# A change to a kernel

A Trainium2 kernel in raw Bass. Each change is traced through the code before it is run; then its result is given, and at the end why.

## The inputs

From the reference program:

~~~python
kernel_name = 'mk_flamingo_gated_d4_seqx_r8_8a6472'
~~~

The reference program's inputs, by name, type and shape:

~~~text
x: float32 [4, 512, 128]
ctx_1024: float32 [4, 77, 128]
mask_BxSxS2_bk0: bool [4, 512, 77]
mask_Bx1x1xS2_bf1: bool [4, 1, 1, 77]
g_xattn: float32 [4]
g_ffn: float32 [4]
L0_xattn_Wq: float32 [128, 128]
L0_xattn_bq: float32 [128]
L0_xattn_Wk: float32 [128, 128]
L0_xattn_bk: float32 [128]
L0_xattn_Wv: float32 [128, 128]
L0_xattn_bv: float32 [128]
L0_xattn_Wo: float32 [128, 128]
L0_xattn_bo: float32 [128]
L0_ffn_router_w: float32 [128, 8]
L0_ffn_router_b: float32 [8]
L0_ffn_expert_w: float32 [8, 128, 128]
L0_ffn_expert_b: float32 [8, 128]
L1_xattn_Wq: float32 [128, 128]
L1_xattn_Wk: float32 [128, 128]
L1_xattn_Wv: float32 [128, 128]
L1_xattn_gq: float32 [128]
L1_xattn_bq: float32 [128]
L1_xattn_gk: float32 [128]
L1_xattn_bk: float32 [128]
L1_xattn_gv: float32 [128]
L1_xattn_bv: float32 [128]
L1_ffn_gate_w: float32 [8, 128]
L1_ffn_wg: float32 [8, 512, 128]
L1_ffn_bg: float32 [8, 512]
L1_ffn_wi: float32 [8, 512, 128]
L1_ffn_bi: float32 [8, 512]
L1_ffn_wo: float32 [8, 128, 512]
L1_ffn_bo: float32 [8, 128]
L2_xattn_Wq: float32 [128, 1024]
L2_xattn_bq: float32 [1024]
L2_xattn_Wk: float32 [128, 1024]
L2_xattn_bk: float32 [1024]
L2_xattn_Wv: float32 [128, 1024]
L2_xattn_bv: float32 [1024]
L2_xattn_Wo: float32 [1024, 128]
L2_xattn_bo: float32 [128]
L2_ffn_g1: float32 [128]
L2_ffn_Wq: float32 [128, 128]
L2_ffn_Wdkv: float32 [128, 64]
L2_ffn_Wuk: float32 [64, 128]
L2_ffn_Wuv: float32 [64, 128]
L2_ffn_Wo: float32 [128, 128]
L2_ffn_g2: float32 [128]
L2_ffn_gate_w: float32 [128, 8]
L2_ffn_w1: float32 [8, 128, 256]
L2_ffn_w2: float32 [8, 256, 128]
L3_xattn_w_q: float32 [128, 128]
L3_xattn_b_q: float32 [128]
L3_xattn_w_k: float32 [128, 128]
L3_xattn_b_k: float32 [128]
L3_xattn_w_v: float32 [128, 128]
L3_xattn_b_v: float32 [128]
L3_xattn_w_o: float32 [128, 128]
L3_xattn_b_o: float32 [128]
L3_ffn_Wp1: float32 [128, 128]
L3_ffn_bp1: float32 [128]
L3_ffn_Wp2: float32 [128, 8]
L3_ffn_bp2: float32 [8]
L3_ffn_W1: float32 [8, 128, 256]
L3_ffn_b1: float32 [8, 256]
L3_ffn_W2: float32 [8, 256, 128]
L3_ffn_b2: float32 [8, 128]
L3_ffn_Wo: float32 [128, 128]
L3_ffn_bo: float32 [128]
~~~

## The kernel

This version passes the check below. Parts that the changes do not touch are left out, as marked.

~~~python
import numpy as np
import concourse.bass as bass
from concourse import mybir
from contextlib import ExitStack
F32 = mybir.dt.float32
BF16 = mybir.dt.bfloat16
F16 = mybir.dt.float16
I32 = mybir.dt.int32
U8 = mybir.dt.uint8
ALU = mybir.AluOpType
ACT = mybir.ActivationFunctionType
AX = mybir.AxisListType
B, S, D = 4, 512, 128
KEYS = 77
H, HD = 16, 8
HD2 = 64
P = 128
TB = S // P
NT = B * TB
HK = H * KEYS
# ... lines 21 to 25 left out
E = 8
HID1 = 512
HID2 = 256
# ... lines 29 to 34 stand in the diff
TOP1, TOP2, TOP2N = 8, 19, 18
RANKS = 17
# ... lines 37 to 40 left out
EXPERT = 2 * HID1 + 2 * J1 + HID1
GATED = 2 * HID1 + 2 * J1
# ... lines 43 to 47 left out
X0, F0, X1, F1, X2, MLA, MOE, X3, F3 = range(9)
KV1 = 2
ROUNDS = {X0: 1, F0: 1, X1: 2, F1: 1, X2: 1, MLA: 2, MOE: 1, X3: 1, F3: 1}
TURNED = {X0: 1, F0: 1, X1: 2, F1: 1, X2: 1, MLA: 1, MOE: 1, X3: 1, F3: 1}
# ... lines 52 to 54 left out
TURN0 = {s: before(TURNED, s, KV1) + (KV1 if s == X1 else 0) for s in range(9)}
X_NEW = {X0: NT, F0: B + NT, X1: NT, F1: 2 * B, X2: NT, MLA: B, MOE: NT * E, X3: B + NT, F3: B}
XNEW0 = {s: 2 + sum(X_NEW[i] for i in range(s)) for s in range(10)}
# ... lines 58 to 60 left out
FOLD = {X0: 0, X1: 1, X3: 2}
WARM = {F1: 10, MLA: 18, MOE: 10, F3: 10}
# ... lines 63 to 88 stand in the diff
class Tile:
    def __init__(self, g, u, k):
# ... lines 91 to 93 left out
    def slot(self, m):
        return self.k % m
def skewed_loop(eng, steps, total, unroll):
    deep = max(lag for _, lag in steps)
    turns = (total - deep) // unroll
    t = 0
    while t < total + deep:
        if t == deep and turns > 1:
            with eng.Fori(0, turns) as g:
                for i in range(unroll):
                    for f, lag in steps:
                        f(Tile(g, unroll, t + i - lag))
            t += turns * unroll
        else:
            for f, lag in steps:
                if 0 <= t - lag < total:
                    f(Tile(None, unroll, t - lag))
            t += 1
class Chain:
    def __init__(self, eng, sem, base=0):
        self.eng, self.sem, self.base, self.k = eng, sem, base, 0
    def link(self, ins):
        self.k += 1
        ins.then_inc(self.sem, 1)
        self.eng.wait_ge(self.sem, self.base + self.k)
GROUPS = {
# ... lines 120 to 129 left out
PLACE = {}
WIDTH = {}
_at = 0
for _g, _items in GROUPS.items():
    _start = _at
    for _n, _w in _items:
        PLACE[_n] = (_at, _w)
# ... lines 137 to 143 stand in the diff
            return ctx.enter_context(nc.sbuf_tensor(name, shape, dt))
        def sem(name):
            return ctx.enter_context(nc.semaphore(name))
        W = sb("W", [P, PACKED])
        def w(name, rows=P):
            a, n = PLACE[name]
            return W[0:rows, a:a + n]
        x = sb("x", [P, NT, D])
        FT = sb("FT", [P, B * S])
        xn_s = sb("xn_s", [P, TB, D])
        xnT_s = sb("xnT_s", [P, S])
        q1_s = sb("q1_s", [P, S])
        qs = sb("qs", [P, 2, P])
# ... lines 157 to 159 left out
        VBD = sb("VBD", [P, HK])
        att = sb("att", [P, 4, HK])
        PT = sb("PT", [P, 2, NC, P])
        C = sb("C", [P, B * HK])
        U = sb("U", [P, E * EXPERT])
        mask_u8 = sb("mask_u8", [P, NT * KEYS], U8)
        mask3_u8 = sb("mask3_u8", [P, CK], U8)
        identb = sb("identb", [P, P], BF16)
# ... lines 168 to 180 left out
        w_all = sb("w_all", [P, NT, E])
# ... lines 182 to 188 left out
        G = att[:, :, :].rearrange("p a n -> p (a n)")[:, 0:12 * NT * E].rearrange("p (k t e) -> p k t e", k=12, e=E)
        xn_at = (xn_s, PT[:, 1, 4:8, :])
# ... lines 191 to 233 left out
        nb3 = C[:, 0:B * HK // 2].bitcast(BF16).rearrange("p (b n) -> p b n", b=B)
        c_s = C[:, 0:B * S]
# ... lines 236 to 249 stand in the diff
        held_at = (KBD_flat[:, 2 * PROB:2 * PROB + VCOLS], att_flat[:, 2 * PROB:2 * PROB + VCOLS])
# ... lines 251 to 257 left out
        wide = PT[:, :, 0:E, :]
        hsum = PT[:, :, E, :]
        ps = ctx.enter_context(nc.psum_tensor("ps", [P, 8, BANK], F32))
        flat = ps[:, :, :].rearrange("p b n -> p (b n)")
        ld = {g: sem(f"loaded_{g}") for g in list(GROUPS) + ["x", "f1", "moe", "mla", "f3", "rope", "m1", "m3"]}
# ... lines 263 to 266 left out
        turned, turned_sb = sem("turned"), sem("turned_copied")
        x_new = sem("x_new")
        gate_chain, exp_gate = sem("gate_chain"), sem("exp_gate")
        router_ps = sem("router_ps")
        w_ready, wT_ps, wT_sb, wb_ps = sem("w_ready"), sem("wT_ps"), sem("wT_sb"), sem("wb_ps")
# ... lines 272 to 275 left out
        kbd, vbd, vw_ps, vw_sb, vw_bo = map(sem, ("kbd_done", "vbd_done", "vw_ps", "vw_sb", "vw_bo"))
        fold_ps, fold_act, fold_dve = sem("fold_ps"), sem("fold_act"), sem("fold_dve")
        staged, scores, scores_read, rowmax, shifted = map(sem, ("q_staged", "scores", "scores_read", "rowmax", "shifted"))
        expd, rowsum, recip, probs, probsT_ps, probsT, attn_out = map(
            sem, ("exp_done", "rowsum", "recip", "probs", "probsT_ps", "probsT", "attn_out"))
        mla_ps, mla_sb, zeros_set, ones_set, mask_set = map(sem, ("mla_ps", "mla_sb", "zeros_set", "ones_set", "mask_set"))
# ... lines 282 to 288 stand in the diff
        stored, scratch_w = sem("stored"), sem("w_staged")
# ... lines 290 to 295 left out
        gi_ps, silu1, gated1, out_ps, out_sb = sem("gi_ps"), sem("silu1"), sem("gated1"), sem("out_ps"), sem("out_sb")
# ... lines 297 to 303 stand in the diff
            return LAYER[s] * NT
        def wait(eng, sm, value):
            if isinstance(value, int) and value <= 0:
                return
            eng.wait_ge(sm, value)
# ... lines 309 to 314 left out
        def cols(b, n=S):
            return bass.ds(b * n, n)
# ... lines 317 to 336 left out
        def put(name, n):
            return NTH[name, n] + 1
        def read(name, n):
            return READS[name, n]
# ... lines 341 to 347 left out
        def _(sp):
            for sm, n in CREDITS:
                sp.sem_inc(sm, n)
            def load(dst, src, g):
                sp.dma_start(dst, src).then_inc(ld[g], 16)
# ... lines 353 to 363 left out
            sp.wait_ge(rows_set, 2)
            sp.dma_start(normed1.rearrange("(t p) d -> p t d", p=P), xn1[:, :, :]).then_inc(xn_out, 16)
            for r in range(SENT):
                sp.wait_ge(sent[r], 16 * len(range(r, SLOTS, SENT)))
            for b in range(B):
                for a in range(K2):
                    rows = bass.ds(a * NT * P + b * S, S)
                    sp.dma_start(back[a][:, b * TB:(b + 1) * TB, :],
# ... lines 372 to 378 stand in the diff
            for b in range(B):
                sp.wait_ge(x_new, XNEW0[F3] + b + 1)
                sp.dma_start(out[b * S:(b + 1) * S, :].rearrange("(t p) d -> p t d", p=P),
                             x[:, b * TB:(b + 1) * TB, :]).then_inc(stored, 16)
            sp.wait_ge(stored, 16 * B)
        @block.tensor
        def _(pe):
            mm = pe.matmul
            ident = w("ident")
# ... lines 388 to 392 left out
            def turn(nth, rounds, rows=P, s=None, b=0):
# ... lines 394 to 396 left out
                bank = 7 if s is None else turn_bank(s, b)
                for i in range(TB):
                    src = xn1[:, b * TB + i, 0:D] if s == F1 else xn_at[nth % 2][0:rows, i, :]
# ... lines 400 to 500 left out
                def score(t):
                    pe.wait_ge(staged, t.n + n0 + 1)
                    if s in (X1, X2):
                        pe.wait_ge(scores_read, t.n + (LAYER[s] - 1) * NT + 1)
                    else:
                        pe.wait_ge(shifted, t.n + n0 + 1)
                    causal = s == X2 and t.k % TB == 0
                    if s == X2:
                        for c in range(3):
                            a, z = c * BANK, min((c + 1) * BANK, HK)
                            m = mm(flat[:, a:z], qs[:, t.slot(2), :], batch(KBD, t.group)[:, a:z],
                                   start=True, stop=not causal)
                            if causal:
                                m = mm(flat[:, a:z], identb[:, :], cmaskb[:, a:z], start=False, stop=True)
                    else:
                        for g in range(RG):
                            rows = slice(32 * g, 32 * g + 32)
                            m = mm(ps[:, g, 0:GK], qs[rows, t.slot(2), :], batch(KBG, t.group)[rows, :],
                                   start=True, stop=s != X3)
                        if s == X3:
                            for g in range(RG):
                                m = mm(ps[:, g, 0:GK], identb[:, :], batch(nb3, t.group)[:, g * GK:(g + 1) * GK],
                                       start=False, stop=True)
                    m.then_inc(scores, 1)
# ... lines 525 to 602 left out
            def routed():
# ... lines 604 to 622 left out
                def down(j):
# ... lines 624 to 627 left out
                    for c in range(J1):
                        pe.wait_ge(gated1, j * J1 + c + 1)
                        at = GATED + c * D
# ... lines 631 to 641 left out
            def q0(b):
                turned_copied(X0, b)
                mm(ps[:, 6, :], w("0wq"), xnT_s[:, :], start=True, stop=True).then_inc(q_ps, 1)
# ... lines 645 to 647 left out
            pe.wait_ge(ld["b"], 16)
# ... lines 649 to 661 stand in the diff
                for i in range(TB):
                    t = mm(ps[:, 3 + b, i * D:(i + 1) * D], xnT_s[:, i * P:(i + 1) * P], w("1wq"), start=True, stop=True)
# ... lines 664 to 675 left out
            pe.wait_ge(ld["d"], 16)
            def latents(b):
# ... lines 678 to 686 stand in the diff
                    pe.wait_ge(extra_read, read(*last))
# ... lines 688 to 711 stand in the diff
                        t = pe.transpose(bank[:, block_of(i)], oT[:, block_of(i)], ident)
                elif name == "mix":
                    for i in range(TB):
                        t = pe.transpose(bank[:, block_of(i)], o_s[:, n * TB + i, :], ident)
                else:
# ... lines 717 to 738 stand in the diff
                if j == 0:
                    if n % 4 == 0:
                        pe.wait_ge(extra_read, read("values", b))
                    if m == 0:
                        wait(pe, oT_sb, u)
                    pe.wait_ge(diag_set, WAYS * (n + 1))
                for g in range(WAYS):
                    at = j * VROW + (4 * c + g) * 4 * VE + m * 2 * VE
                    t = mm(ps[32 * g:32 * g + 32, 6, j * P:S], held_at[b % 2][:, at:at + 32],
                           probabilities(n, g)[:, j * S:j * S + S - j * P],
                           start=(m == 0 and j == 0), stop=(m == 1 and j == TB - 1))
                if j == TB - 1:
                    t.then_inc(pv_ps, 1)
# ... lines 752 to 766 stand in the diff
            keys_values(X3)
            def rotate(b):
# ... lines 769 to 771 left out
                mm(ps[:, 3 + b % 3, :], w("rot"), FT[:, b * S:(b + 1) * S], start=True, stop=True).then_inc(rot_ps, 1)
# ... lines 773 to 810 left out
        def _(act):
# ... lines 812 to 878 left out
                def exponent(t):
                    act.wait_ge(shifted, t.n + n0 + 2)
                    act.wait_ge(probsT_ps, t.n * 3 + 3 * n0 + 3)
                    go(att[:, 2 + t.slot(2), :], att[:, t.slot(2), :], ACT.Exp, scale=scale).then_inc(expd, 1)
# ... lines 883 to 911 left out
            def routed():
# ... lines 913 to 917 left out
                def swish(j):
# ... lines 919 to 921 left out
                    for c in range(J1):
# ... lines 923 to 925 left out
                        go(sg1[:, k, c * P:(c + 1) * P], ps[:, 2 + 2 * k, c * P:(c + 1) * P], ACT.Silu,
                           bias=chosen1[:, k, at:at + 1]).then_inc(silu1, 1)
                def weigh(j):
                    act.wait_ge(out_ps, j + 1)
                    act.wait_ge(weight_set, j + 1)
                    if j >= SENT:
                        act.wait_ge(sent[j % SENT], 16 * (j // SENT))
                    go(result[:, j % SENT, :], ps[:, 6 + j % 2, 0:D], ACT.Copy, scale=weight[:, j % RING:j % RING + 1])\
                        .then_inc(out_sb, 1)
# ... lines 935 to 942 left out
            for b in range(B):
                turned_copy(X0, b, 0, [(xnT_s[:, :], None, None)])
                act.wait_ge(q_ps, b + 1)
                go(FT[:, cols(b)], ps[:, 6, :], ACT.Identity, bias=w("0b")[:, 0:1]).then_inc(q_sb, 1)
            fold_values(X0, 1)
            act.wait_ge(q_sb, B)
            cross(X0, HD ** -0.5)
            starts(act, F0)
            for b in range(B):
# ... lines 952 to 962 stand in the diff
            fold_values(X1, 1)
            for b in range(B):
                turned_copy(X1, b, 1, [(FT[:, cols(b)], w("1gb")[:, 0:1], w("1gb")[:, 1:2])])
            act.wait_ge(turned_sb, TURN0[X1] + 2 * B + 1)
# ... lines 967 to 977 left out
            act.wait_ge(turned_sb, TURN0[X2] + B + 1)
            cross(X2, HD2 ** -0.5)
            starts(act, MLA)
            act.wait_ge(ld["d"], 16)
            for b in range(B):
# ... lines 983 to 1004 stand in the diff
                        for m in range(2):
                            a = m * 3 * VE
# ... lines 1007 to 1018 stand in the diff
                    .then_inc(kq_exp, 1)
            for k in STEPS:
                if k >= 13 and (k - 13) % 8 == 0 and (k - 13) // 8 < UNITS:
                    u = (k - 13) // 8
                    act.wait_ge(pv_ps, 2 * u + 2)
                    if u >= 1:
                        act.wait_ge(extra_ps, put("out", u - 1))
                    go(oT, ps[:, 6, :], ACT.Copy).then_inc(oT_sb, 1)
# ... lines 1027 to 1035 stand in the diff
            gate_exp(2, TOP1 + TOP2 + 12, G[:, 10, :, 0:1], G[:, 11, :, 0:1])
            hidden()
            keys_values(X3)
            for b in range(B):
                turned_copy(X3, b, 0, [(xnT_s[:, :], None, None)])
                act.wait_ge(q_ps, b + 2 * B + 1)
                go(FT[:, cols(b)], ps[:, 6, :], ACT.Identity, bias=w("3b")[:, 0:1]).then_inc(q_sb, 1)
# ... lines 1043 to 1064 left out
        def _(pool):
# ... lines 1066 to 1091 left out
            def cross(s):
                n0 = tiles_before(s)
                def normalize(t):
                    pool.wait_ge(recip, t.n + n0 + 1)
                    p = heads(att[:, 2 + t.slot(2), :])
                    tt(p, p, over_keys(ri[:, t.slot(2), :]), ALU.mult).then_inc(probs, 1)
                skewed_loop(pool, [(normalize, 0)], NT, TB)
            pool.wait_ge(ld["a"], 16)
            values_and_roots(X0)
            cross(X0)
# ... lines 1102 to 1107 stand in the diff
            roots(F1)
            pool.wait_ge(plan_chain, PLANS)
# ... lines 1110 to 1127 left out
            cross(X2)
            starts(pool, MLA)
# ... lines 1130 to 1152 stand in the diff
            for b in range(B):
                t = pool.tensor_scalar(heads(nb3[:, b, :]),
                                       mask3_u8[:, b * KEYS:(b + 1) * KEYS].unsqueeze(1).to_broadcast([P, H, KEYS]),
# ... lines 1156 to 1161 left out
        def _(dve):
            v = nc.vector
            tt, ts, stt = v.tensor_tensor, v.tensor_scalar, v.scalar_tensor_tensor
            def moments(n, src, b, rms=None, rows=P):
# ... lines 1166 to 1172 left out
                at = slice(b * TB, (b + 1) * TB)
# ... lines 1174 to 1240 left out
                def largest(t):
                    if s in (X1, X2):
                        src = heads(att[:, t.slot(2), :])
                        dve.wait_ge(scores_read, t.n + (LAYER[s] - 1) * NT + 2)
                    else:
                        src = group_scores(s)
                        dve.wait_ge(scores, t.n + n0 + 3)
                        dve.wait_ge(expd, t.n + n0 + 1)
                    top = mx[:, t.slot(2), :]
                    if s not in (X1, X2):
                        top = top.rearrange("p (g h) -> p g h", g=RG)
                    v.tensor_reduce(top, src, AX.X, ALU.max).then_inc(rowmax, 1)
# ... lines 1253 to 1376 left out
                c.link(v.tensor_tensor_scan(counts[:, 1, :], w("one").to_broadcast([P, E]), counts[:, 0, :], 0.0,
                                            ALU.mult, ALU.add))
# ... lines 1379 to 1468 left out
            def add_routed(b):
                at = slice(b * TB, (b + 1) * TB)
# ... lines 1471 to 1475 left out
            v.tensor_copy(identb[:, :], w("ident")).then_inc(bf_done, 1)
            dve.wait_ge(ld["x"], 16)
# ... lines 1478 to 1481 left out
            starts(dve, F0)
            dve.wait_ge(ld["b"], 16)
# ... lines 1484 to 1506 stand in the diff
            n0, t0 = ROUND0[X1], TURN0[X1]
# ... lines 1508 to 1553 left out
            norm_y(MLA, n0 + B, rrms)
# ... lines 1555 to 1569 stand in the diff
                    dve.wait_ge(extra_ps, put(name, n))
                    o = ps[:, 7, :].rearrange("p (i g r) -> p i g r", i=TB, g=WAYS)[:, :, :, 0:2 * VE]\
                        .rearrange("p i g (m d) -> p i g m d", m=2)
                    v.reciprocal(rec[:, :, :, :].unsqueeze(4), o[:, :, :, :, HD:VE]).then_inc(m_rec, 1)
                    dve.wait_ge(m_rec, n + 1)
                    half = o_s[:, b * TB:(b + 1) * TB, c * (D // 2):(c + 1) * (D // 2)]
                    tt(half.rearrange("p i (g m d) -> p i g m d", g=WAYS, m=2), o[:, :, :, :, 0:HD],
                       rec[:, :, :, :].unsqueeze(4).to_broadcast([P, TB, WAYS, 2, HD]), ALU.mult).then_inc(extra_read, 1)
                elif name == "write":
                    dve.wait_ge(extra_ps, put(name, n))
                    yb = y[:, tok(n, 0, TB), :]
                    tt(yb, yb, ps[:, 7, :].rearrange("p (i d) -> p i d", d=D), ALU.add)\
                        .then_inc(x_new, 1)
                    if n < B - 1:
                        dve.wait_ge(x_new, XNEW0[MLA] + n + 1)
# ... lines 1585 to 1593 stand in the diff
            moments(ROUND0[MOE] + B - 1, rows_of(y, B - 1), B - 1, rms=B + 2)
# ... lines 1595 to 1598 left out
            dve.wait_ge(ld["e"], 16)
            dve.wait_ge(ld["m3"], 16)
# ... lines 1601 to 1673 left out
def _pack(i):
    f = np.float32
    ident = np.eye(P, dtype=f)
# ... lines 1677 to 1682 left out
    two = lambda a: a.reshape(8, P, D).transpose(1, 0, 2).reshape(P, 8 * D)
    v = {
# ... lines 1685 to 1700 left out
        "step": np.tile(np.arange(NT, dtype=f) * P, (P, 1)),
# ... lines 1702 to 1719 left out
    order = [n for items in GROUPS.values() for n, _ in items]
# ... lines 1721 to 1739 stand in the diff
    inv = (f(10000.0) ** (np.arange(0, HD, 2, dtype=f) / f(HD))).astype(f)
# ... lines 1741 to 1743 left out
def kernel(**inputs):
# ... lines 1745 to 1772 left out
    args = {k: nc.dram_tensor(k, a.shape, mybir.dt.from_np(a.dtype), kind="ExternalInput").ap()
            for k, a in arrays.items()}
# ... lines 1775 to 1781 stand in the diff
~~~

## The check

Each version is built for the chip and then run in the instruction-level simulator with its race detector on. The run must end, and the outputs must be finite and agree with the reference within bounds. A version can fail by a data race, a semaphore race, a deadlock, NaN or inf, wrong values, a read of memory that it has not written, or a refusal by the build. The simulator fills memory that was never written with NaN and refuses most reads of bytes that still belong to an earlier tile. The race detector takes semaphore waits and drains, with what follows from them, as order. Queue order serves between TensorE's matmuls and transposes, except in the row-tile case below; on another engine it does not order a compute instruction's write after an earlier compute instruction's read, whatever the distance. It also counts as data races, when nothing orders them, two engines on one PSUM bank and 32-partition quadrant, reads included; two matmuls from different row tiles of one tiling mode into one bank and quadrant; and two Pool instructions in which different Q7 cores both read or both write the same 16 partitions, the cores being counted from each operand's start partition. A wait on an engine's compute instruction covers its earlier compute instructions. Most reads of SBUF or PSUM bytes last written under another tensor's name are refused, padding included.

## Change 1, to the kernel above

~~~diff
--- before.py
+++ after.py
@@ -29,6 +29,8 @@
 J1, J2 = HID1 // P, HID2 // P
 LAT = 64
 VE = HD + 1
+HALF = 4
+PIECES = 3
 BANK = 512
 NEG = -3.0e38
 SEL = HID2 + J2 + J2 * D + 1
@@ -63,26 +65,25 @@
 WARM_FOLD = 4
 EARLY = 3
 UNIT0 = 2
-UNITS, QUADS = 2 * B, 4 * B
-LEAD = 10
-WAYS = 4
+UNITS, QUADS, WAYS = 2 * B, 4 * B, 4
+LEAD = 8
+LAG = 5
 RINGS = 3
+HOLD = 4
+SIGNS = 96
+STACK = PIECES * PIECES * HD
 PROB = 3 * S + P
 VROW = H * 2 * VE
 VCOLS = TB * VROW + 2 * (16 - VE)
-def four(k):
-    n, s = divmod(k, TB)
-    first = 2 * (s // 2)
-    return n, [(g, i) for i in (2 * (s % 2), 2 * (s % 2) + 1) for g in (first, first + 1)]
 def extra(k):
-    for name, every, offset, count in (("keys", 8, -16, UNITS), ("queries", 8, -14, UNITS), ("rows", 8, -13, UNITS),
-                                       ("values", 16, -11, B), ("turn", 8, -2, UNITS), ("out", 8, 15, UNITS),
-                                       ("mix", 16, 29, B), ("write", 16, 33, B)):
+    for name, every, offset, first, count in (("keys", 16, -20, 1, B), ("queries", 16, -18, 1, B), ("values", 16, -6, 0, B),
+                                              ("turn", 4, -3, 0, QUADS), ("out", 8, 15, 0, UNITS),
+                                              ("mix", 16, 24, 0, B), ("write", 16, 27, 0, B)):
         n, rest = divmod(k - offset, every)
-        if rest == 0 and 0 <= n < count:
+        if rest == 0 and first <= n < count:
             return name, n
     return None
-STEPS = range(-16, 16 * B + 18)
+STEPS = range(-LEAD, 16 * B + 12)
 EXTRAS = [extra(k) for k in STEPS if extra(k) is not None]
 NTH = {e: n for n, e in enumerate(EXTRAS)}
 READS = {e: sum(a != "write" for a, _ in EXTRAS[:n + 1]) for n, e in enumerate(EXTRAS)}
@@ -137,7 +138,7 @@
         _at += _w
     WIDTH[_g] = (_start, _at)
 PACKED = _at
-def build(nc, x_in, packed, w_ffn1, w_moe, w_mla, w_ffn3, rope, mask1, mask3, normed1, sums1, out):
+def build(nc, x_in, packed, w_ffn1, w_moe, w_mla, split2, w_ffn3, rope, mask1, mask3, normed1, sums1, out):
     ctx = ExitStack()
     with ctx:
         def sb(name, shape, dt=F32):
@@ -236,14 +237,19 @@
         o_s = C[:, B * S:2 * B * S].rearrange("p (t d) -> p t d", d=D)
         oT_s = C[:, 2 * B * S:2 * B * S + S]
         unused = (C[:, 2 * B * S + S:2 * B * S + S + S // 2].bitcast(BF16), U[:, 8192 + S:8192 + S + S // 2].bitcast(BF16))
-        keys = U[:, 4096:4096 + 4 * 2 * S].rearrange("p (u m n) -> p u m n", u=4, m=2)
         oT = U[:, 8192:8192 + S]
-        w_q = U[:, 11264:11264 + 2 * P].rearrange("p (c n) -> p c n", c=2)
-        w_uk = U[0:LAT, 11264 + 2 * P:11264 + 4 * P].rearrange("p (c n) -> p c n", c=2)
-        key_rows = U[:, 11264 + 4 * P:11264 + 4 * P + 4]
-        qT = VBD[:, 0:2 * S].rearrange("p (u n) -> p u n", u=2)
-        qmT = (q1_s, xnT_s)
-        q_rows = xn_at
+        stack_at = (W[:, PLACE["2wqT"][0]:PLACE["2wqT"][0] + HOLD * 2 * S], U[:, 4096:4096 + HOLD * 2 * S])
+        keys, queries = (a.bitcast(BF16).rearrange("p (r g n) -> p r g n", r=HOLD, g=WAYS) for a in stack_at)
+        w_q = U[:, 11264:11264 + P]
+        w_uk = U[0:LAT, 11264 + P:11264 + 2 * P]
+        chosen_row = U[:, 11264 + 2 * P:11264 + 2 * P + WAYS]
+        spare_at = PLACE["0we"][0]
+        k_rest, q_rest = W[:, spare_at:spare_at + S], W[:, spare_at + S:spare_at + 2 * S]
+        k_pieces, q_pieces = (a.bitcast(BF16).rearrange("p (i n) -> p i n", i=PIECES)
+                              for a in (W[:, spare_at + 2 * S:spare_at + 2 * S + PIECES * S // 2], VBD[:, 0:PIECES * S // 2]))
+        negT = VBD[:, 768:768 + S // 2].bitcast(BF16)
+        nm = VBD[:, 1024:1024 + 2 * WAYS * TB].rearrange("p (a g i) -> p a g i", a=2, g=WAYS)
+        nm_pieces = VBD[:, 1056:1056 + TB * 32].bitcast(BF16).rearrange("p (a i r) -> p a i r", a=2, i=TB)
         visible = cmaskb[:, 0:2 * S].bitcast(F32)
         homes = [att_flat[:, 0:PROB], att_flat[:, PROB:2 * PROB]] + [VW_flat[:, k * PROB:(k + 1) * PROB] for k in range(3)] \
             + [KBD_flat[:, 0:PROB], KBD_flat[:, PROB:2 * PROB], PT_flat[:, 0:PROB]]
@@ -282,7 +288,13 @@
         extra_ps, extra_read = sem("extra_ps"), sem("extra_read")
         qk_ps, qk_max, kq_ps, kq_exp = map(sem, ("qk_ps", "qk_max", "kq_ps", "kq_exp"))
         diag_set, pv_ps, oT_sb, m_rec = map(sem, ("diag_set", "pv_ps", "oT_sb", "m_rec"))
-        e0_staged, e0_ps, e0_read, e0_summed = map(sem, ("e0_staged", "e0_ps", "e0_read", "e0_summed"))
+        first_ps, k_flat, q_flat, k_chain, q_chain, k_split, q_split = map(
+            sem, ("first_ps", "k_flat", "q_flat", "k_chain", "q_chain", "k_split", "q_split"))
+        k_spilled, q_spilled, rows_zero, nm_chain, nm_split, neg_set = map(
+            sem, ("k_spilled", "q_spilled", "rows_zero", "nm_chain", "nm_split", "neg_set"))
+        stacked = [sem(f"stacked{r}") for r in range(HOLD)]
+        e0_ps, e0_scaled, e0_added, e0_pair, e0_half, e0_chain = map(
+            sem, ("e0_ps", "e0_scaled", "e0_added", "e0_pair", "e0_half", "e0_chain"))
         up_ps, silu, gated, down_ps = map(sem, ("up_ps", "silu", "gated", "down_ps"))
         pol, pol_sb, sel_done, sel_chain = sem("pol"), sem("pol_sb"), sem("sel_done"), sem("sel_chain")
         h3_ps, h3_sb, r3_ps, r3_sb, o3_ps = map(sem, ("h3_ps", "h3_sb", "r3_ps", "r3_sb", "o3_ps"))
@@ -297,7 +309,7 @@
         sent = [sem(f"sent{r}") for r in range(SENT)]
         sum_made = sem("sum_made")
         summed = [sem(f"summed{b}") for b in range(B)]
-        CREDITS = [(turned, 1), (turned_sb, 1), (vw_ps, 2), (vw_sb, 1), (e0_ps, 2), (e0_read, 2), (e0_summed, 2), (up_ps, 2), (silu, 2), (down_ps, 4),
+        CREDITS = [(turned, 1), (turned_sb, 1), (vw_ps, 2), (vw_sb, 1), (up_ps, 2), (silu, 2), (down_ps, 4),
                    (x_new, 2), (scores, 2), (scores_read, 1), (shifted, 1), (expd, 2), (probs, 2), (probsT_ps, 6),
                    (probsT, 3), (attn_out, 2)]
         def tiles_before(s):
@@ -372,7 +384,32 @@
                                  sums1[rows, :].rearrange("(t p) d -> p t d", p=P)).then_inc(summed[b], 16)
             sp.wait_ge(x_new, XNEW0[X2])
             load(U[:, 0:2 * E * HID2], w_moe, "moe")
-            load(U[:, 11264:11264 + 4 * P + 4], w_mla, "mla")
+            load(U[:, 11264:11264 + 2 * P + WAYS], w_mla, "mla")
+            def spill(side, b):
+                done, pieces, out_done = ((k_split, k_pieces, k_spilled), (q_split, q_pieces, q_spilled))[side]
+                sp.wait_ge(done, b + 1)
+                sp.dma_start(split2[side, b].rearrange("i p n -> p i n"), pieces).then_inc(out_done, 16)
+            def stack(side, n):
+                b, c = divmod(n, 4)
+                sp.wait_ge((k_spilled, q_spilled)[side], 16 * (b + 1))
+                for i in range(PIECES):
+                    for j in range(PIECES):
+                        at = HD * (PIECES * i + j)
+                        src = split2[side, b, (i, j)[side], 32 * c:32 * c + 32, :].rearrange("(d g) n -> d g n", g=WAYS)
+                        sp.dma_start((keys, queries)[side][at:at + HD, n % HOLD, :, :], src)\
+                            .then_inc(stacked[n % HOLD], 16)
+            spill(1, 0)
+            spill(0, 0)
+            for n in range(QUADS):
+                if n < HOLD:
+                    sp.wait_ge(rows_zero, 2 * (n + 1))
+                else:
+                    sp.wait_ge(kq_ps, WAYS * TB * (n - HOLD + 1))
+                stack(1, n)
+                stack(0, n)
+                if n % 4 == 3 and n // 4 + 1 < B:
+                    spill(0, n // 4 + 1)
+                    spill(1, n // 4 + 1)
             sp.wait_ge(x_new, XNEW0[MOE])
             load(U[:, 11264:11264 + 2 * S], rope, "rope")
             load(U[:, 4096:4096 + E * SEL], w_ffn3, "f3")
@@ -649,13 +686,15 @@
             prepare(F0, lambda b: route(F0, b, w("0rw")))
             weighted_bias(0, w("0eb", E))
             def experts0(t):
-                pe.wait_ge(e0_staged, t.n + 1)
-                pe.wait_ge(e0_read, t.n + 1)
+                wait(pe, e0_scaled, t - 1)
+                wait(pe, e0_added, t - 1)
                 for c in range(2):
-                    m = mm(ps[:, 6 * t.slot(2) + c, :], qs[:, t.slot(2), :], w("0we")[:, c * BANK:(c + 1) * BANK],
+                    m = mm(ps[:, 6 * (t % 2) + c, :], FT[:, t * P:(t + 1) * P], w("0we")[:, c * BANK:(c + 1) * BANK],
                            start=True, stop=True)
                 m.then_inc(e0_ps, 1)
-            skewed_loop(pe, [(experts0, 0)], NT, TB)
+            pe.wait_ge(turned_sb, TURN0[F0] + B + 1)
+            for t in range(NT):
+                experts0(t)
             keys_values(X1)
             def q1(b):
                 turned_copied(X1, b)
@@ -678,9 +717,15 @@
                 turned_copied(MLA, b)
                 wait(pe, mla_sb, b)
                 mm(ps[0:LAT, 6, :], w("mwd"), FT[:, cols(b)], start=True, stop=True).then_inc(mla_ps, 1)
+                if b == 0:
+                    pe.wait_ge(ld["mla"], 16)
+                    mm(ps[:, 4, :], w_q, FT[:, cols(0)], start=True, stop=True).then_inc(first_ps, 1)
+                elif b == 1:
+                    mm(ps[:, 5, :], w_uk, c_s[0:LAT, cols(0)], start=True, stop=True).then_inc(first_ps, 1)
             prepare(MLA, latents)
-            pe.wait_ge(ld["mla"], 16)
             pe.wait_ge(mla_sb, B)
+            pe.wait_ge(k_flat, 1)
+            pe.wait_ge(q_flat, 1)
             def beside(name, n):
                 if (name, n) != EXTRAS[0]:
                     last = EXTRAS[NTH[name, n] - 1]
@@ -688,24 +733,19 @@
                     if last[0] == "write":
                         pe.wait_ge(x_new, XNEW0[MLA] + last[1] + 1)
                 bank = ps[:, 7, :]
-                b, c = divmod(n, 2)
                 block_of = lambda i: slice(i * P, (i + 1) * P)
                 if name == "keys":
-                    t = mm(bank, w_uk[:, c, :], c_s[0:LAT, cols(b)], start=True, stop=True)
+                    t = mm(bank, w_uk, c_s[0:LAT, cols(n)], start=True, stop=True)
                 elif name == "queries":
-                    t = mm(bank, w_q[:, c, :], FT[:, cols(b)], start=True, stop=True)
-                elif name == "rows":
-                    for i in range(TB):
-                        t = mm(bank[:, block_of(i)], FT[:, b * S + i * P:b * S + (i + 1) * P], w_q[:, c, :],
-                               start=True, stop=True)
+                    t = mm(bank, w_q, FT[:, cols(n)], start=True, stop=True)
                 elif name == "values":
                     for i in range(TB):
                         t = mm(bank[:, block_of(i)], c_s[0:LAT, n * S + i * P:n * S + (i + 1) * P], w("mwuv", LAT),
                                start=True, stop=True)
                 elif name == "turn":
-                    pe.wait_ge(qk_max, 2 * TB * WAYS * (n + 1))
+                    pe.wait_ge(nm_split, n + 1)
                     for i in range(TB):
-                        t = pe.transpose(bank[:, block_of(i)], q_rows[n % 2][:, i, :], ident)
+                        t = mm(ps[SIGNS:P, 7, block_of(i)], nm_pieces[:, n % 2, i, :], identb[:, :], start=True, stop=True)
                 elif name == "out":
                     pe.wait_ge(oT_sb, n + 1)
                     for i in range(TB):
@@ -717,22 +757,23 @@
                     for i in range(TB):
                         t = mm(bank[:, block_of(i)], oT_s[:, block_of(i)], w("mwo"), start=True, stop=True)
                 t.then_inc(extra_ps, 1)
-            def score(n, g, i, t):
-                u, m = divmod(n, 2)
-                rows = slice(32 * g, 32 * g + 32)
-                if t % (2 * TB * WAYS) == 0:
-                    pe.wait_ge(extra_read, read("queries", u))
+            def score(step, way):
+                n, g = divmod(step, WAYS)
+                t, i = WAYS * step + way, TB - 1 - way
+                if g == 0 and way == 0:
+                    pe.wait_ge(stacked[n % HOLD], 16 * 2 * PIECES * PIECES * (n // HOLD + 1))
                 wait(pe, qk_max, t - RINGS + 1)
-                mm(ps[:, 2 * (t % RINGS), 0:(i + 1) * P], qT[rows, u % 2, i * P:(i + 1) * P],
-                   keys[rows, u % 4, m, 0:(i + 1) * P], start=True, stop=True).then_inc(qk_ps, 1)
-            def score_by_key(n, g, j, t):
-                u, m = divmod(n, 2)
-                rows = slice(32 * g, 32 * g + 32)
-                if t % (2 * TB * WAYS) == 0:
-                    pe.wait_ge(extra_read, read("turn", u))
+                mm(ps[:, 2 * (t % RINGS), 0:(i + 1) * P], queries[0:STACK, n % HOLD, g, i * P:(i + 1) * P],
+                   keys[0:STACK, n % HOLD, g, 0:(i + 1) * P], start=True, stop=True).then_inc(qk_ps, 1)
+            def score_by_key(step, j):
+                n, g = divmod(step, WAYS)
+                t = WAYS * step + j
+                if g == 0 and j == 0:
+                    pe.wait_ge(neg_set, n + 1)
                 wait(pe, kq_exp, t - RINGS + 1)
-                mm(ps[:, 2 * (t % RINGS) + 1, 0:S - j * P], keys[rows, u % 4, m, j * P:(j + 1) * P],
-                   qmT[u % 2][rows, j * P:S], start=True, stop=True).then_inc(kq_ps, 1)
+                rows = SIGNS + PIECES * WAYS
+                mm(ps[:, 2 * (t % RINGS) + 1, 0:S - j * P], keys[0:rows, n % HOLD, g, j * P:(j + 1) * P],
+                   queries[0:rows, n % HOLD, g, j * P:S], start=True, stop=True).then_inc(kq_ps, 1)
             def weigh(n, j):
                 u, m = divmod(n, 2)
                 b, c = divmod(u, 2)
@@ -752,15 +793,23 @@
             for k in STEPS:
                 if extra(k) is not None:
                     beside(*extra(k))
-                if 0 <= k - 5 < TB * QUADS:
-                    weigh(*divmod(k - 5, TB))
-                for way in range(WAYS):
-                    if 0 <= k + LEAD < TB * QUADS:
-                        n, which = four(k + LEAD)
-                        score(n, *which[way], WAYS * (k + LEAD) + way)
-                    if 0 <= k < TB * QUADS:
-                        n, which = four(k)
-                        score_by_key(n, *which[way], WAYS * k + way)
+                ahead, now = 0 <= k + LEAD < TB * QUADS, 0 <= k < TB * QUADS
+                if ahead:
+                    score(k + LEAD, 0)
+                    score(k + LEAD, 1)
+                if 0 <= k - LAG < TB * QUADS:
+                    weigh(*divmod(k - LAG, TB))
+                if now:
+                    score_by_key(k, 0)
+                if ahead:
+                    score(k + LEAD, 2)
+                if now:
+                    score_by_key(k, 1)
+                if ahead:
+                    score(k + LEAD, 3)
+                if now:
+                    score_by_key(k, 2)
+                    score_by_key(k, 3)
             prepare(MOE, lambda b: route(MOE, b, w("mgw")))
             pe.wait_ge(ld["moe"], 16)
             experts()
@@ -952,11 +1001,17 @@
                 turned_copy(F0, b, 0, [(FT[:, cols(b)], None, None)])
             gate_exp(0, 3, G[:, 1, :, :], G[:, 2, :, :])
             copy_wT(0)
-            def stage0(t):
-                act.wait_ge(e0_ps, t.n + 1)
-                go(qs[:, t.slot(2), :], FT[:, bass.ds(t.n * P, P)], ACT.Copy).then_inc(e0_staged, 1)
-            act.wait_ge(turned_sb, TURN0[F0] + B + 1)
-            skewed_loop(act, [(stage0, 0)], NT, TB)
+            def scale0(t):
+                act.wait_ge(e0_ps, t + 1)
+                wait(act, e0_pair, t - 1)
+                wait(act, e0_half, t - 1)
+                for e in range(HALF):
+                    m = go(wide[:, t % 2, e, :], ps[:, 6 * (t % 2) + e // 4, e % 4 * D:(e % 4 + 1) * D], ACT.Copy,
+                           scale=w_all[:, t, e:e + 1])
+                m.then_inc(e0_scaled, 1)
+            act.wait_ge(w_ready, 1)
+            for t in range(NT):
+                scale0(t)
             keys_values(X1)
             for b in range(B):
                 turned_copy(X1, b, 0, [(xnT_s[:, :], None, None)])
@@ -983,22 +1038,30 @@
                 turned_copy(MLA, b, 0, [(FT[:, cols(b)], w("mg")[:, 0:1], None)])
                 act.wait_ge(mla_ps, b + 1)
                 go(c_s[0:LAT, cols(b)], ps[0:LAT, 6, :], ACT.Copy).then_inc(mla_sb, 1)
-            act.wait_ge(ld["mla"], 16)
+                if b == 0:
+                    act.wait_ge(first_ps, 1)
+                    go(q_rest, ps[:, 4, :], ACT.Copy, scale=HD ** -0.5).then_inc(q_flat, 1)
+                elif b == 1:
+                    act.wait_ge(first_ps, 2)
+                    go(k_rest, ps[:, 5, :], ACT.Copy).then_inc(k_flat, 1)
             act.wait_ge(ones_set, 4)
             def beside(name, n):
                 if name in ("out", "write"):
                     return
                 act.wait_ge(extra_ps, put(name, n))
                 bank = ps[:, 7, :]
-                by_tile = bank.rearrange("p (i d) -> p i d", d=D)
                 if name == "keys":
-                    for m in range(2):
-                        t = go(keys[:, n % 4, m, :], bank, ACT.Identity, scale=key_rows[:, m:m + 1],
-                               bias=key_rows[:, 2 + m:3 + m])
+                    act.wait_ge(k_split, n)
+                    go(k_rest, bank, ACT.Copy).then_inc(k_flat, 1)
+                    act.wait_ge(k_flat, n + 1)
+                    act.sem_inc(extra_read, 1)
+                    return
                 elif name == "queries":
-                    t = go(qT[:, n % 2, :], bank, ACT.Copy, scale=HD ** -0.5)
-                elif name == "rows":
-                    t = go(q_rows[n % 2][:, :, :], by_tile, ACT.Copy, scale=HD ** -0.5)
+                    act.wait_ge(q_split, n)
+                    go(q_rest, bank, ACT.Copy, scale=HD ** -0.5).then_inc(q_flat, 1)
+                    act.wait_ge(q_flat, n + 1)
+                    act.sem_inc(extra_read, 1)
+                    return
                 elif name == "values":
                     for i in range(TB):
                         half = held_at[n % 2][:, i * VROW:(i + 1) * VROW].rearrange("p (r k) -> p r k", k=4 * VE)
@@ -1007,12 +1070,15 @@
                             t = go(half[:, :, a:a + HD], bank[:, i * P:(i + 1) * P]
                                    .rearrange("p (r m d) -> p r m d", m=2, d=HD)[:, :, m, :], ACT.Copy)
                 elif name == "turn":
-                    t = go(qmT[n % 2][:, :], bank, ACT.Copy)
+                    wait(act, neg_set, n)
+                    t = go(negT[SIGNS:SIGNS + PIECES * WAYS, :], ps[SIGNS:SIGNS + PIECES * WAYS, 7, :], ACT.Copy)
                 else:
                     t = go(oT_s, bank, ACT.Copy)
                 t.then_inc(extra_read, 1)
-            def exponent(n, g, j, t):
-                if t % (TB * WAYS) == 0:
+            def exponent(step, j):
+                n, g = divmod(step, WAYS)
+                t = WAYS * step + j
+                if g == 0 and j == 0:
                     wait(act, pv_ps, n - 1)
                 act.wait_ge(kq_ps, t + 1)
                 go(probabilities(n, g)[:, j * S:j * S + S - j * P], ps[:, 2 * (t % RINGS) + 1, 0:S - j * P], ACT.Exp)\
@@ -1027,9 +1093,8 @@
                 if extra(k) is not None:
                     beside(*extra(k))
                 if 0 <= k < TB * QUADS:
-                    n, which = four(k)
-                    for way in range(WAYS):
-                        exponent(n, *which[way], WAYS * k + way)
+                    for j in range(TB):
+                        exponent(k, j)
             starts(act, MOE)
             for b in range(B):
                 turned_copy(MOE, b, 0, [(FT[:, cols(b)], w("mg")[:, 1:2], None)])
@@ -1102,6 +1167,16 @@
             pool.wait_ge(ld["m1"], 16)
             pool.tensor_scalar(C[:, 0:NT * KEYS], mask_u8[:, :], 1.0e9, -1.0e9, ALU.mult, ALU.add).then_inc(mneg_set, 1)
             roots(F0)
+            def sum0(t):
+                pool.wait_ge(e0_scaled, t + 1)
+                a = wide[:, t % 2, 0:HALF // 2, :]
+                tt(a, a, wide[:, t % 2, HALF // 2:HALF, :], ALU.add).then_inc(e0_pair, 1)
+                pool.wait_ge(e0_pair, t + 1)
+                if t >= 2:
+                    pool.wait_ge(x_new, XNEW0[F0] + B + t - 1)
+                tt(hsum[:, t % 2, :], wide[:, t % 2, 0, :], wide[:, t % 2, 1, :], ALU.add).then_inc(e0_half, 1)
+            for t in range(NT):
+                sum0(t)
             values_and_roots(X1)
             roots(X1, 1)
             cross(X1)
@@ -1130,23 +1205,82 @@
             roots(MLA)
             for b in range(B):
                 root(ROUND0[MLA] + B + b, b, msq, rrms)
+            pool.wait_ge(ld["mla"], 16)
+            def fill(r):
+                pool.memset(queries[:, r, :, :], 0.0).then_inc(rows_zero, 1)
+                pool.tensor_copy(keys[:, r, :, :], chosen_row.unsqueeze(2).to_broadcast([P, WAYS, S]))\
+                    .then_inc(rows_zero, 1)
+            fill(0)
+            def split(side, b, ops):
+                rest, pieces, chain, flat_set = ((k_rest, k_pieces, k_chain, k_flat), (q_rest, q_pieces, q_chain, q_flat))[side]
+                done, spilled = ((k_split, k_spilled), (q_split, q_spilled))[side]
+                for op in ops:
+                    if op == 0:
+                        pool.wait_ge(flat_set, b + 1)
+                        wait(pool, spilled, 16 * b)
+                        t = pool.tensor_copy(pieces[:, 0, :], rest)
+                    elif op == 1:
+                        t = tt(rest, rest, pieces[:, 0, :], ALU.subtract)
+                    elif op == 2:
+                        t = pool.tensor_copy(pieces[:, 1, :], rest)
+                    else:
+                        tt(pieces[:, 2, :], rest, pieces[:, 1, :], ALU.subtract).then_inc(done, 1)
+                        pool.wait_ge(done, b + 1)
+                        return
+                    t.then_inc(chain, 1)
+                    pool.wait_ge(chain, 3 * b + op + 1)
+            split(1, 0, range(4))
+            split(0, 0, range(4))
+            for r in range(1, HOLD):
+                fill(r)
             for held in held_at:
                 pool.memset(held, 0.0).then_inc(zeros_set, 1)
-            pool.wait_ge(zeros_set, 2)
+            pool.memset(nm_pieces, 0.0).then_inc(zeros_set, 1)
+            pool.wait_ge(zeros_set, 3)
             for held in held_at:
                 for m in range(2):
                     ones = held[:, 0:TB * VROW].rearrange("p (r k) -> p r k", k=4 * VE)
                     a = m * 3 * VE + HD
                     pool.memset(ones[:, :, a:a + 1], 1.0).then_inc(ones_set, 1)
+            def split_max(n):
+                pool.wait_ge(qk_max, WAYS * TB * (n + 1))
+                if n >= 2:
+                    pool.wait_ge(extra_ps, put("turn", n - 2))
+                rest = nm[:, n % 2, :, :]
+                by_head = nm_pieces[:, n % 2, :, 0:PIECES * WAYS].rearrange("p i (g k) -> p g i k", k=PIECES)
+                piece = lambda k: by_head[:, :, :, k]
+                pool.tensor_copy(piece(0), rest).then_inc(nm_chain, 1)
+                pool.wait_ge(nm_chain, 3 * n + 1)
+                tt(rest, rest, piece(0), ALU.subtract).then_inc(nm_chain, 1)
+                pool.wait_ge(nm_chain, 3 * n + 2)
+                pool.tensor_copy(piece(1), rest).then_inc(nm_chain, 1)
+                pool.wait_ge(nm_chain, 3 * n + 3)
+                tt(piece(2), rest, piece(1), ALU.subtract).then_inc(nm_split, 1)
+                pool.wait_ge(nm_split, n + 1)
+            def spread(n):
+                wait(pool, diag_set, WAYS * n - 2)
+                pool.wait_ge(extra_read, read("turn", n))
+                rows = slice(SIGNS, SIGNS + PIECES * WAYS)
+                pool.tensor_copy(queries[rows, n % HOLD, :, :],
+                                 negT[rows, :].unsqueeze(1).to_broadcast([PIECES * WAYS, WAYS, S])).then_inc(neg_set, 1)
+                pool.wait_ge(neg_set, n + 1)
             def hide_later_keys(n, g):
+                pool.wait_ge(kq_exp, WAYS * (WAYS * n + g + 1))
                 diag = probabilities(n, g).rearrange("p (c n) -> p c n", n=P)[:, 0:PROB // P:TB, :]
                 pool.affine_select(diag, diag, [[0, TB], [1, P]], ALU.is_ge, 0.0, base=0, channel_multiplier=-1)\
                     .then_inc(diag_set, 1)
-            for n in range(QUADS):
-                for half in range(2):
-                    pool.wait_ge(kq_exp, TB * WAYS * n + 2 * WAYS * (half + 1))
-                    for g in (2 * half, 2 * half + 1):
-                        hide_later_keys(n, g)
+            for k in STEPS:
+                n, rest = divmod(k + 4, 4)
+                if rest == 0 and 0 <= n < QUADS:
+                    split_max(n)
+                b, rest = divmod(k + 19, 16)
+                if 1 <= b < B and rest < 4:
+                    split(rest // 2, b, range(2 * (rest % 2), 2 * (rest % 2) + 2))
+                if 0 <= k - 1 < TB * QUADS:
+                    hide_later_keys(*divmod(k - 1, WAYS))
+                n, rest = divmod(k + 2, 4)
+                if rest == 0 and 0 <= n < QUADS:
+                    spread(n)
             starts(pool, MOE)
             roots(MOE)
             pool.wait_ge(ld["m3"], 16)
@@ -1484,23 +1618,26 @@
             norm_x(F0, EARLY)
             gate(F0, 0, 0, tg[:, 4:5])
             add_weighted_bias(0)
-            def weigh_experts(t):
-                dve.wait_ge(e0_ps, t.n + 3)
-                dve.wait_ge(e0_summed, t.n + 1)
-                ys = flat[:, 6 * BANK * t.slot(2):(6 * t.slot(2) + 2) * BANK].rearrange("p (e d) -> p e d", d=D)
-                wt = w_all[:, bass.ds(t.n, 1), :].rearrange("p t e -> p (t e)").unsqueeze(2).to_broadcast([P, E, D])
-                tt(wide[:, t.slot(2)], ys, wt, ALU.mult).then_inc(e0_read, 1)
-            def sum_experts(t):
-                dve.wait_ge(e0_read, t.n + 3)
-                dve.wait_ge(x_new, t.n + XNEW0[F0] + B - 1)
-                v.tensor_reduce(hsum[:, t.slot(2), :], wide[:, t.slot(2)].rearrange("p e d -> p d e"), AX.X, ALU.add)\
-                    .then_inc(e0_summed, 1)
             def add_experts(t):
-                dve.wait_ge(e0_summed, t.n + 3)
-                xt = x[:, bass.ds(t.n, 1), :].rearrange("p t d -> p (t d)")
-                tt(xt, xt, hsum[:, t.slot(2), :], ALU.add).then_inc(x_new, 1)
+                dve.wait_ge(e0_ps, t + 1)
+                xt = x[:, t, :]
+                for e in range(HALF, E):
+                    m = stt(xt, ps[:, 6 * (t % 2) + e // 4, e % 4 * D:(e % 4 + 1) * D], w_all[:, t, e:e + 1], xt,
+                            ALU.mult, ALU.add)
+                    if e < E - 1:
+                        c.link(m)
+                m.then_inc(e0_added, 1)
+            def add_scaled(t):
+                dve.wait_ge(e0_half, t + 1)
+                dve.wait_ge(e0_added, t + 1)
+                tt(x[:, t, :], x[:, t, :], hsum[:, t % 2, :], ALU.add).then_inc(x_new, 1)
             dve.wait_ge(x_new, XNEW0[F0] + B)
-            skewed_loop(dve, [(weigh_experts, 0), (sum_experts, 1), (add_experts, 2)], NT, TB)
+            c = Chain(dve, e0_chain)
+            for t in range(NT + 1):
+                if t < NT:
+                    add_experts(t)
+                if t >= 1:
+                    add_scaled(t - 1)
             starts(dve, X1)
             dve.wait_ge(kv_ps, KV_PS0[X1] + 1)
             kv = [lambda i, r=r: ps[0:KEYS, i // 2, (2 * (i % 2) + r) * D:(2 * (i % 2) + r + 1) * D] for r in range(KV1)]
@@ -1555,15 +1692,16 @@
             v.memset(visible[:, 0:S - P], 0.0).then_inc(mask_set, 1)
             v.tensor_copy(visible[:, S - P:S], w("mcm")).then_inc(mask_set, 1)
             dve.wait_ge(mask_set, 2)
-            def largest(n, g, i, t):
-                u, m = divmod(n, 2)
-                if t % (2 * TB * WAYS) == 0:
-                    dve.wait_ge(extra_read, read("rows", u))
+            def largest(step, way):
+                n, g = divmod(step, WAYS)
+                t, i = WAYS * step + way, TB - 1 - way
+                if g == 0 and way == 0:
+                    wait(dve, nm_split, n - 1)
                 dve.wait_ge(qk_ps, t + 1)
                 wait(dve, qk_max, t - 1)
-                z, at = (i + 1) * P, 32 * g + VE * m + HD
+                z = (i + 1) * P
                 v.tensor_tensor_reduce(unused[t % 2][:, 0:z], ps[:, 2 * (t % RINGS), 0:z], visible[:, S - z:S], -1.0, -NEG,
-                                       ALU.add, ALU.min, q_rows[u % 2][:, i, at:at + 1]).then_inc(qk_max, 1)
+                                       ALU.add, ALU.min, nm[:, n % 2, g, i:i + 1]).then_inc(qk_max, 1)
             def beside(name, n):
                 if name == "out":
                     b, c = divmod(n, 2)
@@ -1585,9 +1723,8 @@
                         moments(ROUND0[MOE] + n, rows_of(y, n), n, rms=n + 3)
             for k in STEPS:
                 if 0 <= k + LEAD < TB * QUADS:
-                    n, which = four(k + LEAD)
                     for way in range(WAYS):
-                        largest(n, *which[way], WAYS * (k + LEAD) + way)
+                        largest(k + LEAD, way)
                 if extra(k) is not None:
                     beside(*extra(k))
             starts(dve, MOE)
@@ -1721,19 +1858,15 @@
     for n in order:
         assert v[n].shape == (P, PLACE[n][1]), (n, v[n].shape)
     return np.ascontiguousarray(np.concatenate([v[n] for n in order], 1))
-def _places():
-    return np.array([[32 * (h % 8 // 2) + VE * (h % 2) + d for d in range(HD)] for h in range(8)]).reshape(-1)
 def _mla(i):
     f = np.float32
-    out = np.zeros((P, 4 * P + 4), f)
-    for c in range(2):
-        out[:, c * P + _places()] = i["L2_ffn_Wq"][:, c * D // 2:(c + 1) * D // 2]
-        out[:LAT, (2 + c) * P + _places()] = i["L2_ffn_Wuk"][:, c * D // 2:(c + 1) * D // 2]
-    for m in range(2):
-        for g in range(WAYS):
-            a = 32 * g + VE * m
-            out[a:a + HD, 4 * P + m] = 1.0
-            out[a + HD, 4 * P + 2 + m] = 1.0
+    head_of = [8 * (c // 2) + 2 * g + c % 2 for c in range(4) for _ in range(HD) for g in range(WAYS)]
+    at = np.array([HD * h + r // WAYS % HD for r, h in enumerate(head_of)])
+    out = np.zeros((P, 2 * P + WAYS), f)
+    out[:, 0:P] = i["L2_ffn_Wq"][:, at]
+    out[:LAT, P:2 * P] = i["L2_ffn_Wuk"][:, at]
+    for g in range(WAYS):
+        out[SIGNS + PIECES * g:SIGNS + PIECES * (g + 1), 2 * P + g] = 1.0
     return out
 def _rope():
     f = np.float32
@@ -1775,7 +1908,8 @@
     out = nc.dram_tensor("out_x", (B * S, D), F32, kind="ExternalOutput").ap()
     normed1 = nc.dram_tensor("normed1", (NT * P, ROW), F32, kind="Internal").ap()
     sums1 = nc.dram_tensor("sums1", ((K2 * NT + SLOTS) * P, D), F32, kind="Internal").ap()
-    build(nc, args["in_x"], args["in_packed"], args["in_ffn1"], args["in_moe"], args["in_mla"], args["in_ffn3"], args["in_rope"],
+    split2 = nc.dram_tensor("split2", (2, B, PIECES, P, S), BF16, kind="Internal").ap()
+    build(nc, args["in_x"], args["in_packed"], args["in_ffn1"], args["in_moe"], args["in_mla"], split2, args["in_ffn3"], args["in_rope"],
           args["in_mask1"], args["in_mask3"], normed1, sums1, out)
     r = _run(nc, [arrays], core_ids=[0])
     return r.results[0]["out_x"].reshape(B, S, D)
~~~

### Trace

1. The hunks in order.
   - Constants: LEAD 8, LAG 5, HOLD 4, a new `extra` table, and STEPS = range(-8, 76).
   - Views: `keys`/`queries` become bf16 rings in W and U; pieces, `negT`, `nm` and `nm_pieces` go in W and VBD.
   - Semaphores: the e0 set is replaced, the split/stack set is added, and three credits go.
   - SP: spills to DRAM `split2` and stacking DMAs.
   - PE: `experts0` reads FT; first projections use banks 4/5; turns, scores and order are new.
   - ACT: `scale0`, k/q flat copies, `negT`.
   - Pool: `sum0`, `fill`, `split`, `split_max`, `spread`, interleaved `hide_later_keys`.
   - DVE: `add_experts`, `add_scaled`, `largest`.
   - Host: `_mla` packing and the `split2` tensor.

2. Does the `extra` table collide or fall off the end? Values run at -6,10,26,42; keys 1..3 at -4,12,28; queries at -2,14,30; turns at -3,1,...,57; outs at 15,...,71; mixes at 24,...,72; writes at 27,...,75. Modulo 16 these are 10, 12, 14, {1,5,9,13}, {7,15}, 8, 11, all distinct. The last, 75, is in STEPS. Keys 0 and queries 0 are made in `latents`. Closed.

3. First-layer experts: can PE overwrite a bank still being read? Tile t uses banks 0,1 or 6,7. `wait(pe, e0_scaled, t - 1)` and `wait(pe, e0_added, t - 1)` make tile 2 wait for tile 0 on both readers. ACT reads e<4, bank `6 * (t % 2)`; DVE reads e>=4, the bank above it. The two engines never share a bank, so the PSUM collision rule of the Trainium skill is kept.

4. `wide` and `hsum` reuse. ACT at t=2 waits for `e0_pair`>=1 and `e0_half`>=1, so both Pool reads of slot 0 are done. Pool's second add waits for `e0_pair`. For `hsum` at t=2 Pool waits `XNEW0[F0] + B + 1`, the increment of `add_scaled(0)`. At t=15 it waits for B+14, that of `add_scaled(13)`, the same slot.

5. DVE in-place sums: each of e=4,5,6 is linked through `e0_chain`, and e=7 raises `e0_added`, which `add_scaled(t)` waits for. The skill warns that DVE read-after-write needs a semaphore; each dependent pair has one. The F0 x_new count is still B + NT. `w_ready` orders ACT's scale; on DVE the earlier x_new wait follows the weighted bias, which follows the weights. PE's bank release at `keys_values(X1)` lies in omitted lines and is left there.

6. First MLA projections. `latents(0)` waits for `ld["mla"]` and writes bank 4; b=1 writes bank 5 after `wait(pe, mla_sb, 1)`, so `c_s` of block 0 exists. Score banks are 0,2,4 and 1,3,5. Could a score overwrite bank 4 or 5 before ACT reads it? `pe.wait_ge(k_flat, 1)` and the `q_flat` wait close it.

7. VBD extents: q_pieces 0..768 columns, negT 768..1024, nm 1024..1056, nm_pieces 1056..1184; the row is 16*77=1232. Each ring is 4*2*512=4096 fp32 columns = 8192 bf16 = 4 slots x 4 x 512. U rings end at 8192, where `oT` begins; the moe load ends at 4096. What lies after `2wqT` and `0we` in W is in omitted GROUPS lines.

8. Splitting. Pool writes piece 0, subtracts, copies, subtracts, each with a wait. ACT rewrites `k_rest` only after `act.wait_ge(k_split, n)`. Pool rewrites pieces only after spilled 16*b. For b=1, keys come at k=-4 and `split(0,1)` at -3,-2; queries at -2 and `split(1,1)` at -1,0. For b=3 the split at k=29 needs `k_spilled` 48; SP issues that DMA after stack 7, whose wait kq_ps>=64 is met at k=15, but the spill itself needs that same split?

9. Step 8's last clause is corrected: `wait(pool, spilled, 16 * b)` with b=3 needs three spills, blocks 0..2. The third is `spill(0,2)`, which needs `k_split` 3, from the split at k=13,14. No cycle.

10. Stacking. Each slot gets 2*9 DMAs of 16, total 288; PE waits `288 * (n // HOLD + 1)`, the full total, so partial counts of shared DMAs cannot satisfy it. Refilling slot 0 with n=4 waits kq_ps>=16, all four by-key steps of quad 0 (k=3); quad 4 is scored from k=8. SP first passes `spill(1,1)`, needing `q_split` 2 from Pool k=0. The source `(d g) n` of 32 rows gives [8,4,512], matching the destination; `_mla` orders columns as 32c+4d+g with head 8(c//2)+2g+c%2, matching weighing.

11. Unwritten rows under K=108? Rows 0..71 come from DMA after `rows_zero`>=2(n+1). Rows 72..95 have queries zero and keys `chosen_row`=0 there. Rows 96..107 have keys 1 for three rows per g, queries from `negT`. All written; no NaN.

12. Maximum path. `largest` at n waits `nm_split`>=n-1, so the pair of slot n%2 is free. `split_max(n)` at k=4n-4 needs qk_max 16(n+1), made at k=4n-5. The turn at 4n-3 waits `nm_split` n+1 and multiplies [128,32] by identb into partitions 96..127 of bank 7, a legal column position. Unused columns were zeroed before `zeros_set` 3. ACT reads only 96..107. nm_pieces reuse waits for turn n-2.

13. `spread(n)` starts at partition 96, so Q7 core 0 touches partitions that core 6 touches elsewhere: a race with `hide_later_keys`? At k=4n-2 the hides done are steps 0..4n-3, count 4n-2, exactly `wait(pool, diag_set, WAYS * n - 2)`. After it `pool.wait_ge(neg_set, n + 1)` holds later work. For n=0 the preceding `split` ended in a wait. Closed. Overwriting slot n%4 is ordered through kq_exp back to PE's older reads. ACT's single `negT` waits `neg_set` n.

14. Liveness at the middle. PE by-key at k=4n needs `neg_set` n+1 from Pool k=4n-2, which needs kq_exp of step 4n-3. `weigh` of quad n at k=4n+5 needs diag_set 4n+4, reached at Pool k=4n+4. ACT at k=4n waits pv_ps n-1; quad n-2 is finished by PE's weigh at k=4n, issued before `score_by_key(k, 0)`. oT at 13+8u follows pv_ps 2u+2, ending at k=8u+12. Last weigh is k=68, last oT 69, out 71.

15. `extra_read`: for keys/queries ACT waits its own `k_flat`/`q_flat` before `sem_inc`, and each next extra waits for the previous read, so increments stay serial. Values 2 at k=26 overwrites held slot 0, last weighed at k=20 on PE, before the matmul ACT waits for.

16. Numbers: three bf16 pieces and all nine products carry fp32-scale accuracy, accumulated in fp32; the maximum's three pieces are added in the same way. Nothing suggests a deviation.

17. No fault was found. The riskiest new access is `spread` on partitions 96..107 beside full-partition Pool work, closed by the `diag_set` and `neg_set` waits. The remaining doubt is the hidden W layout under the rings and the omitted bank release after F0. The forecast is a pass.

Verdict before the run: it passes the check (chance of passing: 77 in 100).

### Result

The version passed the check. It also gave the right result on a Trainium2 chip.

## Why change 1 passed

A near version failed with a data race:

~~~text
RaceCondition: Serialization hazard (Pool instruction with Q7 core 4 writing SBUF partitions 64-79 then Pool instruction with Q7 core 0 writing SBUF partitions 64-79): the earlier instruction is Pool instruction #208 and engine Pool is only synchronized with Pool instructions through #204 when the current instruction issues; two Q7 cores both reading, or both writing, the same 16 SBUF partitions at the same time can corrupt data and hang the Pool engine (seen on trn2 hardware). Make the Pool engine wait for the earlier instruction's completion before it issues the current one.
Earlier instruction:
[cut]
~~~

From that version to this one:

~~~diff
--- before.py
+++ after.py
@@ -1208,6 +1208,6 @@
             pool.wait_ge(ld["mla"], 16)
             def fill(r):
-                pool.memset(queries[64:SIGNS, r, :, :], 0.0).then_inc(rows_zero, 1)
-                pool.tensor_copy(keys[64:P, r, :, :], chosen_row[64:P, :].unsqueeze(2).to_broadcast([64, WAYS, S]))\
+                pool.memset(queries[:, r, :, :], 0.0).then_inc(rows_zero, 1)
+                pool.tensor_copy(keys[:, r, :, :], chosen_row.unsqueeze(2).to_broadcast([P, WAYS, S]))\
                     .then_inc(rows_zero, 1)
             fill(0)
@@ -1226,4 +1226,5 @@
                     else:
                         tt(pieces[:, 2, :], rest, pieces[:, 1, :], ALU.subtract).then_inc(done, 1)
+                        pool.wait_ge(done, b + 1)
                         return
                     t.then_inc(chain, 1)
@@ -1256,9 +1257,12 @@
                 pool.wait_ge(nm_chain, 3 * n + 3)
                 tt(piece(2), rest, piece(1), ALU.subtract).then_inc(nm_split, 1)
+                pool.wait_ge(nm_split, n + 1)
             def spread(n):
+                wait(pool, diag_set, WAYS * n - 2)
                 pool.wait_ge(extra_read, read("turn", n))
                 rows = slice(SIGNS, SIGNS + PIECES * WAYS)
                 pool.tensor_copy(queries[rows, n % HOLD, :, :],
                                  negT[rows, :].unsqueeze(1).to_broadcast([PIECES * WAYS, WAYS, S])).then_inc(neg_set, 1)
+                pool.wait_ge(neg_set, n + 1)
             def hide_later_keys(n, g):
                 pool.wait_ge(kq_exp, WAYS * (WAYS * n + g + 1))
@@ -1270,9 +1274,9 @@
                 if rest == 0 and 0 <= n < QUADS:
                     split_max(n)
-                if 0 <= k - 1 < TB * QUADS:
-                    hide_later_keys(*divmod(k - 1, WAYS))
                 b, rest = divmod(k + 19, 16)
                 if 1 <= b < B and rest < 4:
                     split(rest // 2, b, range(2 * (rest % 2), 2 * (rest % 2) + 2))
+                if 0 <= k - 1 < TB * QUADS:
+                    hide_later_keys(*divmod(k - 1, WAYS))
                 n, rest = divmod(k + 2, 4)
                 if rest == 0 and 0 <= n < QUADS:
~~~

Pool counts its Q7 cores from each operand's start partition (the check), and two cores may not both write the same 16 partitions unless a wait for the earlier instruction's completion or an explicit drain separates them (the message asks for the wait; the skill adds that consecutive Pool instructions are no barrier).

In the near version `fill` began at 64: `queries[64:SIGNS, r, :, :]`. There core 0 writes 64-79, which core 4 writes in an instruction that starts at 0. The message reports exactly that order. The later instruction is therefore a `fill` write, likely the `memset`. The earlier one is not named: likely a `root` call before `fill(0)`. The last `tt` of `split(0, 0, range(4))` also carried no wait, but the wait on `k_chain` covers the instruction just before it, which does not fit a Pool engine synchronized only through #204 with the earlier instruction at #208.

This version starts both `fill` operands at 0, so core 4 keeps 64-79, which removes the reported pair. It also adds `pool.wait_ge(done, b + 1)`.

The easiest place to break is now `spread`, which starts at 96: core 0 takes partitions that core 6 takes elsewhere. `wait(pool, diag_set, WAYS * n - 2)` covers the hides of steps 0 to 4n-3, and `pool.wait_ge(neg_set, n + 1)` holds back what follows. The message does not concern those partitions; removing only the `spread` waits is not run.

The trace in hindsight. The forecast was right. Step 13 came nearest to the reported hazard: it counted cores from `spread`'s start at 96 and found waits on both sides; the recount gives hides of steps 0 to 4n-3, count 4n-2, which equals the `diag_set` wait. It did not discuss `fill`, whose start at 0 needs no guard against other start-0 writes. Step 9 rightly withdraws the doubt of a cycle that closes step 8. Steps 5, 7 and 17 left doubts on unseen lines: the bank release after the first experts and the layout of W. The pass settles these for this version, and the chip run gave the right result. Step 5's remark on the weights before DVE reads them also leaned on left-out code.

To carry over. When a Pool instruction's operand starts at a partition other than its neighbours' do, recount the Q7 cores from that start and look for a completion wait on both sides wherever they touch the same 16 partitions.
